# A change to a kernel

A Trainium2 kernel in raw Bass. Each change is traced through the code before it is run; then its result is given, and at the end why.

## The inputs

From the reference program:

~~~python
kernel_name = 'mk_perceiver_d2_seqx_r2_98d705'
~~~

The reference program's inputs, by name, type and shape:

~~~text
x: float32 [4, 128, 512]
ctx_1024: float32 [4, 2048, 512]
mask_1x1xSxS2_bk0: bool [1, 1, 128, 2048]
L0_xattn_Wq: float32 [512, 512]
L0_xattn_bq: float32 [512]
L0_xattn_Wk: float32 [512, 512]
L0_xattn_bk: float32 [512]
L0_xattn_Wv: float32 [512, 512]
L0_xattn_bv: float32 [512]
L0_xattn_Wo: float32 [512, 512]
L0_xattn_bo: float32 [512]
L0_attn_w_attn: float32 [512, 2056]
L0_attn_w_proj: float32 [1024, 512]
L0_attn_ln_w: float32 [64]
L0_ffn_rw1: float32 [512, 2048]
L0_ffn_rb1: float32 [2048]
L0_ffn_rw2: float32 [2048, 8]
L0_ffn_rb2: float32 [8]
L0_ffn_w1: float32 [8, 512, 2048]
L0_ffn_b1: float32 [8, 2048]
L0_ffn_w2: float32 [8, 2048, 512]
L0_ffn_b2: float32 [8, 512]
L1_xattn_Wq: float32 [512, 512]
L1_xattn_bq: float32 [512]
L1_xattn_Wk: float32 [512, 512]
L1_xattn_bk: float32 [512]
L1_xattn_Wv: float32 [512, 512]
L1_xattn_bv: float32 [512]
L1_xattn_Wo: float32 [512, 512]
L1_xattn_bo: float32 [512]
L1_xattn_gamma: float32 [512]
L1_xattn_beta: float32 [512]
L1_attn_ln_w: float32 [512]
L1_attn_ln_b: float32 [512]
L1_attn_tmk: float32 [512]
L1_attn_tmv: float32 [512]
L1_attn_tmr: float32 [512]
L1_attn_decay_w: float32 [512]
L1_attn_Wk: float32 [512, 512]
L1_attn_Wv: float32 [512, 512]
L1_attn_Wr: float32 [512, 512]
L1_attn_Wo: float32 [512, 512]
L1_ffn_router_w: float32 [512, 8]
L1_ffn_router_b: float32 [8]
L1_ffn_we_gate: float32 [8, 512, 512]
L1_ffn_we_up: float32 [8, 512, 512]
L1_ffn_we_down: float32 [8, 512, 512]
~~~

## The kernel

This version passes the check below. Parts that the changes do not touch are left out, as marked.

~~~python
from contextlib import ExitStack
import numpy as np
import concourse.bass as bass
from concourse import mybir
from concourse.alu_op_type import AluOpType as ALU
ACT = mybir.ActivationFunctionType
AX = mybir.AxisListType
F32 = mybir.dt.float32
F32R = mybir.dt.float32r
U8 = mybir.dt.uint8
U32 = mybir.dt.uint32
P = 128
D = 512
C = D // P
NB = 4
TOK = NB * P
KEYS = 2048
HEADS = 16
HD = D // HEADS
# ... lines 20 to 22 left out
QH, KVH, RD = 16, 8, 64
# ... lines 24 to 27 left out
class Mem:
# ... lines 29 to 32 left out
    def sb(self, name, shape, dt=F32):
        return self.ctx.enter_context(self.nc.sbuf_tensor(f"{self.stage}_{name}", shape, dt))
# ... lines 35 to 41 left out
class Steps:
    def __init__(self, engine, sem, turn=0, per_turn=0):
        self.engine, self.sem, self.base, self.n = engine, sem, turn * per_turn, 0
    def then(self, ins):
        self.mark(ins)
        self.engine.wait_ge(self.sem, self.base + self.n)
# ... lines 48 to 50 left out
    def wait(self):
        self.engine.wait_ge(self.sem, self.base + self.n)
def f32(ap):
    return ap.bitcast(F32)
# ... lines 55 to 58 left out
def keep_busy(pe, k, bank, n):
    for _ in range(2 * n):
        pe.matmul(bank[:, 0:2 * P], k["warm"][:, 0:P], k["warm"][:], start=True, stop=True)
# ... lines 62 to 67 left out
def measure_rows(nc, s, k, x, b, twice=False):
    s.then(nc.vector.bn_stats(k["stats"][:, b, :], x[:, b, :]))
    s.then(nc.vector.bn_aggr(k["mv"][:, b, :], k["stats"][:, b, :]))
    s.mark(nc.vector.tensor_scalar_add(k["ve"][:, 0, b:b + 1], k["mv"][:, b, 1:2], LN_EPS))
    if twice:
        s.mark(nc.vector.tensor_scalar(k["ve"][:, 1, b:b + 1], k["mv"][:, b, 1:2], 1.0 + LN_EPS, LN_EPS * LN_EPS, ALU.mult, ALU.add))
# ... lines 74 to 87 left out
def stage_constants(nc, k):
    with ExitStack() as ctx:
        m = Mem(nc, ctx, "const", k["spent"])
        filled, cut = m.sem("filled"), m.sem("cut")
# ... lines 92 to 109 left out
def after(engine, sem, n):
    if n > 0:
        engine.wait_ge(sem, n)
def stage_cross(nc, k, name, t, L, x, x_in, mask, norm, prefetch):
# ... lines 114 to 121 left out
    LAG = 2
# ... lines 123 to 127 left out
    with ExitStack() as ctx:
        m = Mem(nc, ctx, name, k["spent"])
        wk_hi, wk_lo = (m.sb(n, [P, C * D], F32R) for n in ("wk_hi", "wk_lo"))
        wv_hi, wv_lo = (tile[:, 0, :] for tile in k["home"])
# ... lines 132 to 140 left out
        part, acc = m.sb("part", [P, 2, D]), m.sb("acc", [P, 2, D])
# ... lines 142 to 169 left out
        step, gap_done, wt_done, wn_done, scaled, joined = (sem(s) for s in ("step", "gap_done", "wt_done", "wn_done", "scaled", "joined"))
        a_turned, aT_done, out_made, out_read = (sem(s) for s in ("a_turned", "aT_done", "out_made", "out_read"))
        done, acc_scaled, early_scaled, early_joined, late_joined = (sem(s) for s in ("done", "acc_scaled", "early_scaled", "early_joined", "late_joined"))
        ps = k["ps"]
        S, TB, OB, KV = ps[0:4], ps[4:6], ps[6], ps[7]
        QB = (S[2], OB, TB[1], TB[0])
        YB = (KV, KV, KV, S[3])
# ... lines 177 to 188 left out
        with nc.Block() as block:
# ... lines 190 to 227 left out
            def _(pool):
# ... lines 229 to 233 left out
                def join(g):
# ... lines 235 to 242 left out
                    for j, rows in enumerate((acc[:, b % 2, :], part[:, i % 2, :])):
                        heads = rows.rearrange("p (h d) -> p h d", h=HEADS)
# ... lines 245 to 278 left out
            def _(pe):
# ... lines 280 to 294 left out
                def project_v(g, n):
# ... lines 296 to 302 left out
                    to = TB[at] if at < LAG else KV
# ... lines 304 to 323 left out
                def scores(u):
# ... lines 325 to 330 left out
                    for i, (q_part, k_part) in enumerate(((qhi, khi), (qhi, klo), (qlo, khi))):
                        for h in range(HPT):
                            rows = slice(h * HD, (h + 1) * HD)
# ... lines 334 to 454 left out
            def _(dve):
# ... lines 456 to 491 left out
                def keep_q(c):
# ... lines 493 to 501 left out
                    nc.vector.tensor_tensor(qlo[:, c, :], qf[:, c, :], f32(qhi[:, c, :]), ALU.subtract).then_inc(q_done, 1)
# ... lines 503 to 507 left out
                def max_of(u, h):
# ... lines 509 to 518 left out
                    else:
                        nc.vector.tensor_reduce(into, S[h][:], AX.X, ALU.max, negate=True).then_inc(max_done, 1)
# ... lines 521 to 524 left out
                def keep_output(u):
# ... lines 526 to 532 left out
                    to = acc[:, b % 2, :] if i == 0 else part[:, i % 2, :]
                    dve.wait_ge(o_turned, u + 1)
                    nc.vector.tensor_copy(to[:, o * P:(o + 1) * P], OB[:, P:2 * P]).then_inc(oc_done, 1)
                def join_block(u):
# ... lines 537 to 540 left out
                    nc.vector.tensor_tensor(new.rearrange("p (h d) -> p h d", h=HPT), OB[:, P:2 * P].rearrange("p (h d) -> p h d", h=HPT),
                                            wn[:, 1, o * HPT:(o + 1) * HPT].unsqueeze(2).to_broadcast([P, HPT, HD]), ALU.mult).then_inc(oc_done, 1)
# ... lines 543 to 545 left out
                def fold_max(g):
                    b, i = g // NCH, g % NCH
                    dve.wait_ge(max_done, HPT * C * (g + 1))
                    s.wait()
# ... lines 550 to 553 left out
                    nc.vector.tensor_tensor(gap[:, 0, :], new, old, ALU.subtract).then_inc(gap_done, 1)
                    nc.vector.tensor_tensor(gap[:, 1, :], new, here, ALU.subtract).then_inc(gap_done, 1)
# ... lines 556 to 568 left out
                def finish(b):
                    dve.wait_ge(x_ready, NB)
                    dve.wait_ge(out_made, b + 1)
                    if norm:
                        nc.vector.tensor_tensor(y[b], YB[b][:], bo_row[:], ALU.add).then_inc(out_read, 1)
                    else:
                        nc.vector.tensor_tensor(x[:, b, :], x[:, b, :], YB[b][:], ALU.add).then_inc(out_read, 1)
# ... lines 576 to 651 left out
                if norm:
                    measure_out(2)
                    s.wait()
# ... lines 655 to 657 left out
                    s.wait()
# ... lines 659 to 667 left out
            def _(act):
                def split_wk():
# ... lines 670 to 673 left out
                    nc.scalar.copy(wk_hi[:], wk_raw).then_inc(wk_split, 1)
                def split_first(at):
# ... lines 676 to 678 left out
                    nc.scalar.copy(wv_hi[:, of], wv_raw[:, of]).then_inc(wv_split, FIRST)
                    for c in range(at, at + FIRST):
                        nc.scalar.copy(chi[0][:, c, :], raw[:, c, :]).then_inc(chi_done, 1)
                def high_part(g, c):
# ... lines 683 to 690 left out
                    nc.scalar.copy(chi[g % 2][:, c, :], raw[:, c, :]).then_inc(chi_done, 1)
                def deviations():
                    if x_in is not None:
                        act.wait_ge(var_done, 1)
                    nc.scalar.sqrt(std[:], row_ve).then_inc(std_done, 1)
                def keep_xT():
                    for c in (0, 1):
                        act.wait_ge(x_turned, c + 1)
                        nc.scalar.copy(xT[:, c, :], S[c][:]).then_inc(xT_done, 1)
                def high_k(g, o):
                    act.wait_ge(k_made, C * g + o + 1)
                    nc.scalar.activation(khi[:, g % 2, o, :], KV[:], ACT.Identity, bias=bk_col[:, o:o + 1]).then_inc(khi_done, 1)
                def keep_v(g, n):
# ... lines 704 to 713 left out
                    nc.scalar.copy(v[:, at % VR, :], (TB[at] if at < LAG else KV)[:]).then_inc(v_done, 1)
                def exponent(u, h):
# ... lines 716 to 721 left out
                    nc.scalar.activation(pr[:, u % 2, h, :], S[h][:], ACT.Exp, bias=nmax[:, b % 2, i, at:at + 1],
                                         scale=-1.0 if masked else 1.0,
                                         accum_out=den[:, b % 2, i, at:at + 1]).then_inc(exp_done, 1)
                def keep_turned(u, n):
                    act.wait_ge(p_turned, T4 * u + n + 1)
                    after(act, pv_made, u)
                    nc.scalar.copy(pt[:, n, :], TB[1][:]).then_inc(pt_act, 1)
                def keep_output(u):
                    act.wait_ge(pv_made, u + 1)
                    nc.scalar.copy(oT[:, u % 2, :], OB[:, 0:P]).then_inc(oT_done, 1)
# ... lines 732 to 737 left out
                def keep_a(b, half):
                    act.wait_ge(a_turned, 2 * b + half + 1)
                    after(act, out_made, b)
                    for c in (0, 1):
                        at = 2 * half + c
                        src = TB[half][:, c * P:(c + 1) * P] if b == NB - 1 else OB[:, (2 + c) * P:(3 + c) * P]
                        nc.scalar.activation(aT[:, at, :], src, ACT.Identity, bias=bv_col[:, at:at + 1]).then_inc(aT_done, 1)
# ... lines 745 to 749 left out
                deviations()
# ... lines 751 to 801 left out
def stage_retention(nc, k, t, x, x_out, slots, prefetch):
    QD, KD = QH * RD, KVH * RD
    WIDE = QD + 2 * KD + KVH
    ROT = QH + KVH
    NPJ = WIDE // D + 1
    with ExitStack() as ctx:
# ... lines 808 to 810 left out
        wp = m.sb("wp", [P, 2 * C, D])
        rot = m.sb("rot", [P, 2, RD])
        lnw = m.sb("lnw", [P, 1])
        causal = m.sb("causal", [P, P])
        upto = m.sb("upto", [P, P])
        later = m.sb("later", [P, P])
# ... lines 817 to 819 left out
        qkr = m.sb("qkr", [P, ROT, RD])
        qks = m.sb("qks", [P, ROT, RD])
        qr = m.sb("qr", [P, QH, RD])
# ... lines 823 to 829 stand in the diff
        um, ru = m.sb("um", [P, QH]), m.sb("ru", [P, QH])
# ... lines 831 to 837 stand in the diff
        S = {}
# ... lines 839 to 852 stand in the diff
                for g in (4, 2, 3):
                    n = min(D, WIDE - g * D)
                    sp.dma_start(w[:, :, (g - 2) * D:(g - 2) * D + n], t["L0_attn_w_attn"][:, :, g * D:g * D + n]).then_inc(w_in[g], 16)
                sp.dma_start(rot[:], t["rotary"]).then_inc(S["const_in"], 16)
                for i in range(P // RD):
                    sp.dma_start(lnw[i * RD:(i + 1) * RD, :], t["L0_attn_ln_w"].rearrange("(d o) -> d o", o=1),
                                 allow_slow_non_contiguous=True).then_inc(S["lnw_in"], 16)
                sp.dma_start(wp[:], t["L0_attn_w_proj"]).then_inc(S["wp_in"], 16)
                sp.wait_ge(S["zero"], 1)
                sp.dma_start(slots.rearrange("(i p) d -> p i d", p=P), zero[:].to_broadcast([P, slots.shape[0] // P, D])) \
                    .then_inc(S["zeroed"], 16)
                sp.wait_ge(S["zeroed"], 16)
                for i, src in enumerate(prefetch):
                    sp.wait_ge(S["proj"], (NB - 1) * NPJ + i + 1)
                    land_next(sp, k, i, src)
                if x_out is not None:
                    for b in range(NB):
                        sp.wait_ge(S["res"], b + 1)
                        sp.dma_start(x_out[b], x[:, b, :]).then_inc(S["stored"], 16)
                    sp.wait_ge(S["stored"], 16 * NB)
            @block.gpsimd
            def _(pool):
                clear_spent(nc, k["spent"])
                nc.gpsimd.memset(vx[:, :, :, RD:RD + 1], 1.0).then_inc(S["filled"], 1)
                nc.gpsimd.memset(zero[:], 0.0).then_inc(S["zero"], 1)
                nc.gpsimd.affine_select(out=causal[:], in_=k["ones"][:], compare_op=ALU.is_ge, fill=0.0, base=0,
                                        pattern=[[-1, P]], channel_multiplier=1).then_inc(S["filled"], 1)
                nc.gpsimd.affine_select(out=upto[:], in_=k["ones"][:], compare_op=ALU.is_ge, fill=0.0, base=0,
                                        pattern=[[1, P]], channel_multiplier=-1).then_inc(S["filled"], 1)
                nc.gpsimd.affine_select(out=later[:], in_=k["ones"][:], compare_op=ALU.is_gt, fill=0.0, base=0,
                                        pattern=[[-1, P]], channel_multiplier=1).then_inc(S["filled"], 1)
            @block.tensor
            def _(pe):
                def turn_x(b):
                    pe.wait_ge(S["xn"], b + 1)
                    for c in range(C):
                        last = pe.transpose(ps[b][:, c * P:(c + 1) * P], xn[:, b, c * P:(c + 1) * P], k["ident"][:])
# ... lines 890 to 896 stand in the diff
                        elif b == 0:
                            pe.wait_ge(w_in[g], 16)
                        else:
# ... lines 900 to 903 left out
                        if at >= 2:
                            pe.wait_ge(S["proj_read"], b * NPJ + at - 1)
                        for c in range(C):
                            last = pe.matmul(ps[5 + at % 2][:, 0:n], xT[:, b, c, :], early[g][:, c, :] if g < 2 else w[:, c, (g - 2) * D:(g - 2) * D + n],
# ... lines 908 to 914 stand in the diff
                            pe.wait_ge(S["rotated"], 3 * b + 2)
                        if i == 1:
                            pe.wait_ge(S["proj_read"], (b + 1) * NPJ)
                        if i == 2:
                            pe.wait_ge(S["rotated"], 3 * b + 3)
                            pe.wait_ge(S["qk_copied"], 3 * b + 1)
                        for j in range(4):
                            at = ((i % 2) * 4 + j) * P
# ... lines 923 to 934 stand in the diff
                    pe.wait_ge(S["xT"], NB)
                    for r in range(2):
                        for h in range(KVH):
# ... lines 938 to 940 left out
                def multiply_values(b, i):
                    pe.wait_ge(S["a_copied"], 4 * b + i + 1)
                    for h in range(4 * i, 4 * i + 4):
                        last = pe.matmul(ps[i][:, (h % 4) * (RD + 1):(h % 4 + 1) * (RD + 1)], aT[:, h, :],
                                         vx[:, b, h // 2, :], start=True, stop=True)
# ... lines 946 to 951 stand in the diff
                        if i >= 2:
                            pe.wait_ge(S["a_copied"], 4 * b + i - 1)
                        for j in range(4):
                            last = pe.transpose(ps[4 + i % 2][:, j * P:(j + 1) * P], s_abs[:, i * 4 + j, :], k["ident"][:])
                        last.then_inc(S["a_turned"], 1)
                        if b == NB - 1 and i > 0:
# ... lines 958 to 983 stand in the diff
                    turn_x(b)
                turn_qk(0)
                sum_decay(0)
                for b in range(NB):
                    scores(b)
                    if b + 1 < NB:
# ... lines 990 to 1003 stand in the diff
                def keep_xT(b):
# ... lines 1005 to 1011 stand in the diff
                    src = ps[5 + at % 2]
                    if g < 3:
                        ins = nc.scalar.copy(qk[:, g * 8:(g + 1) * 8, :], src[:].rearrange("p (h d) -> p h d", d=RD))
                    elif g == 3:
                        ins = nc.scalar.copy(vx[:, b, :, 0:RD], src[:].rearrange("p (h d) -> p h d", d=RD))
# ... lines 1017 to 1025 stand in the diff
                    for i in range(3):
                        act.wait_ge(S["qk_turned"], 3 * b + i + 1)
                        dst = (qT if i < 2 else kT)[:, (i % 2) * 4:(i % 2 + 1) * 4, :].rearrange("p h t -> p (h t)")
                        nc.scalar.copy(dst, ps[4 + i % 2][:]).then_inc(S["qk_copied"], 1)
                def decays(b):
                    for i in range(2):
                        act.wait_ge(S["decay_made"], 2 * b + i + 1)
                        nc.scalar.activation(decay[:, i * 4:(i + 1) * 4, :].rearrange("p h s -> p (h s)"), ps[6 + i][:],
                                             ACT.Exp, scale=0.5).then_inc(S["decay_exp"], 1)
                def magnitudes(b):
                    for r in range(2):
                        act.wait_ge(S["scores"], 2 * b + r + 1)
                        nc.scalar.activation(s_abs[:, r * KVH:(r + 1) * KVH, :], ps2[r][:].rearrange("p (h s) -> p h s", s=P), ACT.Abs,
                                             scale=float(RD) ** -0.5).then_inc(S["abs"], 1)
# ... lines 1040 to 1042 left out
                def keep_a_part(b, i):
                    act.wait_ge(S["a_turned"], 4 * b + i + 1)
                    nc.scalar.copy(aT[:, i * 4:(i + 1) * 4, :].rearrange("p h t -> p (h t)"), ps[4 + i % 2][:]).then_inc(S["a_copied"], 1)
# ... lines 1046 to 1048 left out
                def last_squares():
                    for i in range(4):
                        if i % 2 == 0:
                            act.wait_ge(S["r_ready"], NB + i // 2)
                        for h in range(4 * i, 4 * i + 4):
                            last = nc.scalar.activation(s_abs[:, h, :], u[:, h, :], ACT.Square, scale=ru[:, h:h + 1])
                        last.then_inc(S["squared"], 1)
                        if i > 0:
                            keep_a_part(NB - 1, i - 1)
                    keep_a_part(NB - 1, 3)
                def weigh_output(half):
# ... lines 1060 to 1072 stand in the diff
                early, final = slice(0, NB - 1), slice(NB - 1, NB)
                nc.scalar.sqrt(std[:, early], ve[:, early]).then_inc(S["std"], 1)
# ... lines 1075 to 1084 stand in the diff
                decays(0)
                for b in range(NB):
                    more = b + 1 < NB
# ... lines 1088 to 1098 stand in the diff
                        deviations(b - 1, 0, QH)
# ... lines 1100 to 1109 stand in the diff
                        keep_qk(b + 1)
# ... lines 1111 to 1119 stand in the diff
                s = Steps(dve, S["lstep"])
                def normalise(b):
                    nc.vector.tensor_scalar(xn[:, b, :], x[:, b, :], mv[:, b, 0:1], rstd[:, b:b + 1],
                                            ALU.subtract, ALU.mult).then_inc(S["xn"], 1)
                def turn_pairs(heads):
                    n = heads.stop - heads.start
                    pairs = qk[:, heads].rearrange("p h (i e) -> p h i e", e=2)
                    spairs = qks[:, heads].rearrange("p h (i e) -> p h i e", e=2)
                    sinp = rot[:, 1, :].rearrange("p (i e) -> p i e", e=2)
                    s.mark(nc.vector.tensor_tensor(qkr[:, heads], qk[:, heads], rot[:, 0:1, :].to_broadcast([P, n, RD]), ALU.mult))
                    for e in range(2):
                        sin_e = sinp[:, :, e].unsqueeze(1).to_broadcast([P, n, RD // 2])
                        s.mark(nc.vector.tensor_tensor(spairs[:, :, :, e], pairs[:, :, :, 1 - e], sin_e, ALU.mult))
                def open_gate():
# ... lines 1134 to 1146 stand in the diff
                    dve.wait_ge(S["proj_read"], 3)
                    turn_pairs(slice(0, QH))
                    dve.wait_ge(S["e_gate"], 1)
                    nc.vector.tensor_scalar_add(gate[:, 3, :], gate[:, 2, :], 1.0).then_inc(S["gate_1"], 1)
                    s.wait()
                    for r in range(2):
                        mine = slice(r * KVH, (r + 1) * KVH)
                        nc.vector.tensor_tensor(qr[:, r:QH:2, :], qkr[:, mine], qks[:, mine], ALU.add).then_inc(S["rotated"], 1)
                    cut_decay(0)
                    dve.wait_ge(S["proj_read"], 4)
                    turn_pairs(slice(QH, ROT))
                    s.wait()
# ... lines 1159 to 1188 stand in the diff
                    for r in range(2):
                        dve.wait_ge(S["abs"], 2 * b + r + 1)
                        for e in range(2):
                            heads, mine = slice(r * KVH + e, (r + 1) * KVH, 2), slice(r * KVH // 2, (r + 1) * KVH // 2)
                            s.mark(nc.vector.scalar_tensor_tensor(out=u[:, heads, :], in0=s_abs[:, heads, :], scalar=1e-30,
                                                                  in1=decay[:, mine, :], op0=ALU.add, op1=ALU.mult))
                        if b == NB - 1:
                            half = slice(r * KVH, (r + 1) * KVH)
                            s.wait()
                            s.then(nc.vector.tensor_reduce(um[:, half], u[:, half, :], AX.X, ALU.max))
                            nc.vector.reciprocal(ru[:, half], um[:, half]).then_inc(S["r_ready"], 1)
                    if b < NB - 1:
# ... lines 1201 to 1209 stand in the diff
                    for i, four, num in groups:
                        dve.wait_ge(S["num"], 4 * b + i + 1)
                        s.mark(nc.vector.reduce_sum(col[:, 0, four], num[:, :, 0:RD], AX.X))
                        s.mark(nc.vector.tensor_scalar_add(col[:, 1, four], num[:, :, RD], 1e-6))
                    s.wait()
                    s.mark(nc.vector.tensor_scalar(col[:, 2, heads], col[:, 0, heads], 1.0 / RD, None, ALU.mult))
                    s.then(nc.vector.scalar_tensor_tensor(out=col[:, 3, heads], in0=col[:, 1, heads], scalar=1e-9, in1=col[:, 1, heads],
                                                          op0=ALU.mult, op1=ALU.mult))
# ... lines 1218 to 1232 stand in the diff
                def add_output(b):
                    dve.wait_ge(S["out_made"], b + 1)
                    nc.vector.tensor_tensor(x[:, b, :], x[:, b, :], YB[b][:], ALU.add).then_inc(S["res"], 1)
# ... lines 1236 to 1241 left out
                nc.vector.tensor_scalar_add(ve[:, NB - 1:NB], mv[:, NB - 1, 1:2], LN_EPS).then_inc(S["final"], 1)
# ... lines 1243 to 1246 left out
                dve.wait_ge(S["filled"], 4)
                normalise(NB - 1)
                dve.wait_ge(S["const_in"], 16)
                rotate_first()
                for b in range(NB):
# ... lines 1252 to 1271 stand in the diff
def stage_experts(nc, k, name, t, x, x_out, xg, od, layer, prefetch, second):
    HT = HID // P if layer == 0 else C
    GR = HT // C
# ... lines 1275 to 1298 left out
    place = {block: n for n, block in enumerate(stream)}
    ps_of = k["ps"]
    with ExitStack() as ctx:
# ... lines 1302 to 1312 left out
        whi = [k["home"][0]] + [m.sb(f"whi{i + 1}", [P, n, C * D], F32R) for i, n in enumerate(sizes)]
        wlo = [k["home"][1]] + [m.sb(f"wlo{i + 1}", [P, n, C * D], F32R) for i, n in enumerate(sizes)]
# ... lines 1315 to 1345 left out
        part = ob[:, 0, :]
# ... lines 1347 to 1364 left out
        before = m.sb("before", [P, P])
# ... lines 1366 to 1373 left out
        s_ = {n: m.sem(n) for n in ("rw_in", "b_in", "wide", "folds", "xThi", "here", "late_made", "probs", "late_turned", "late_kept", "dstep", "std", "xn", "turned", "xT", "h_made", "h_read", "logits_made",
                                    "logits_kept", "logits", "gap", "e2", "filled", "cut", "taken", "seen", "ranked", "slots", "owners", "scattered",
                                    "we", "we_turned", "weT", "y_made", "y_added", "b1_more", "out", "stored", "summed", "squared", "low_slots", "late_apart", "low_prob", "late_near", "xn_hi", "xn_lo", "xT_late")}
# ... lines 1377 to 1382 left out
        hhi_done, hlo_done, out_made, out_kept = (m.sem(n) for n in ("hhi", "hlo", "out_made", "out_kept"))
# ... lines 1384 to 1387 left out
        ps = k["ps"]
        HB, TB, OB, XB = ps[0:2], ps[2:4], ps[4:6], ps[6]
# ... lines 1390 to 1393 left out
        with nc.Block() as block:
            @block.sync
            def _(sp):
# ... lines 1397 to 1457 left out
                if x_out is not None:
                    for b in range(NB):
                        sp.wait_ge(s_["out"], b + 1)
                        sp.dma_start(x_out[b], x[:, b, :]).then_inc(s_["stored"], 16)
                    sp.wait_ge(s_["stored"], 16 * NB)
            @block.gpsimd
            def _(pool):
                clear_spent(nc, k["spent"])
                nc.gpsimd.memset(rw2_wide, 0.0).then_inc(s_["filled"], 1)
                nc.gpsimd.memset(seen[:, 0, :], 0.0).then_inc(s_["cut"], 1)
                nc.gpsimd.affine_select(out=before[:], in_=k["ones"][:], compare_op=ALU.is_gt, fill=0.0, base=0,
                                        pattern=[[1, P]], channel_multiplier=-1).then_inc(s_["cut"], 1)
                for to, pattern, base in ((number[:], [[1, NE]], 0), (first_slot[:], [[P, NE]], 0),
# ... lines 1471 to 1473 left out
                    nc.gpsimd.iota(to, pattern=pattern, base=base, channel_multiplier=0,
                                   allow_small_or_imprecise_dtypes=True).then_inc(s_["cut"], 1)
                pool.wait_ge(s_["filled"], 1)
# ... lines 1477 to 1480 left out
                for b in range(NB):
                    pool.wait_ge(s_["xn_hi"], b + 1)
                    nc.gpsimd.tensor_tensor(xn_lo[:, b, :], xn[:, b, :], f32(xn_hi[:, b, :]), ALU.subtract).then_inc(s_["xn_lo"], 1)
# ... lines 1484 to 1495 left out
            def _(pe):
# ... lines 1497 to 1545 left out
                pe.wait_ge(s_["cut"], 9)
# ... lines 1547 to 1629 left out
                def turn_h(g):
# ... lines 1631 to 1635 left out
                    to = TB[g % 2] if first else TB[0]
# ... lines 1637 to 1917 left out
                nc.vector.tensor_reduce(fold[:], k["ident"][:].rearrange("p (g e) -> p e g", g=C)[:, 0:NE, :], AX.X, ALU.add) \
# ... lines 1919 to 2019 left out
                        nc.vector.tensor_tensor(k["home"][1][:, n, :], k["land"][i][:], f32(k["home"][0][:, n, :]), ALU.subtract) \
# ... lines 2021 to 2115 left out
def stage_rwkv(nc, k, t, x, x_out, prefetch):
    KINDS = 3
    with ExitStack() as ctx:
# ... lines 2119 to 2143 left out
        ps = k["ps"]
        with nc.Block() as block:
# ... lines 2146 to 2168 left out
            def _(pe):
                def flat(tile, c):
# ... lines 2171 to 2211 left out
            def _(act):
# ... lines 2213 to 2243 left out
                for b in range(NB):
                    nc.scalar.activation(z[:, b, :], x[:, b, :], ACT.Identity, bias=shift[:, b:b + 1],
                                         scale=grow[:, b:b + 1]).then_inc(s_["xz"], 1)
# ... lines 2247 to 2256 left out
            def _(dve):
                s = Steps(dve, s_["dstep"])
                def low_weights(i):
                    dve.wait_ge(s_["whi"], i + 1)
                    nc.vector.tensor_tensor(wlo[i][:], raw[i % 2], f32(whi[i][:]), ALU.subtract).then_inc(s_["wlo"], 1)
# ... lines 2262 to 2316 left out
def build(nc, t, out, stages=99):
# ... lines 2318 to 2321 left out
    with ExitStack() as ctx:
        k = {
            "ident": ctx.enter_context(nc.sbuf_tensor("ident", [P, P], F32)),
            "ones": ctx.enter_context(nc.sbuf_tensor("ones", [P, P], F32)),
            "warm": ctx.enter_context(nc.sbuf_tensor("warm", [P, 2 * P], F32R)),
            "stats": ctx.enter_context(nc.sbuf_tensor("row_stats", [P, NB, 6], F32)),
            "mv": ctx.enter_context(nc.sbuf_tensor("row_mv", [P, NB, 2], F32)),
            "ve": ctx.enter_context(nc.sbuf_tensor("row_ve", [P, 2, NB], F32)),
            "low_mean": ctx.enter_context(nc.sbuf_tensor("low_mean", [P, NB], F32)),
            "row_var": ctx.enter_context(nc.sbuf_tensor("row_var", [P, NB], F32)),
            "home": [ctx.enter_context(nc.sbuf_tensor(n, [P, 2, C * D], F32R)) for n in ("home_hi", "home_lo")],
            "land": [ctx.enter_context(nc.sbuf_tensor(f"land{i}", [P, C * D], F32)) for i in range(2)],
# ... lines 2334 to 2337 left out
            "root": ctx.enter_context(nc.sbuf_tensor("root", [P, 1], F32)),
# ... lines 2339 to 2344 left out
        rows = ctx.enter_context(nc.sbuf_tensor("rows", [P, NB, D], F32))
# ... lines 2346 to 2416 left out
~~~

## The check

Each version is built for the chip and then run in the instruction-level simulator with its race detector on. The run must end, and the outputs must be finite and agree with the reference within bounds. A version can fail by a data race, a semaphore race, a deadlock, NaN or inf, wrong values, a read of memory that it has not written, or a refusal by the build. The simulator fills memory that was never written with NaN and refuses most reads of bytes that still belong to an earlier tile.

## Change 1, to the kernel above

~~~diff
--- before.py
+++ after.py
@@ -823,7 +823,8 @@
         kr = m.sb("kr", [P, KVH, RD])
         vx = m.sb("vx", [P, NB, KVH, RD + 1])
         gate = m.sb("gate", [P, 6, KVH])
-        cut = m.sb("cut", [P, KVH, P])
+        cut_hi, cut_lo = m.sb("cut_hi", [P, KVH, P], F32R), m.sb("cut_lo", [P, KVH, P], F32R)
+        upto_r, step_hi, step_lo = m.sb("upto_r", [P, P], F32R), m.sb("step_hi", [P, KVH], F32R), m.sb("step_lo", [P, KVH])
         decay = m.sb("decay", [P, KVH, P])
         qT, kT = m.sb("qT", [P, KVH, P]), m.sb("kT", [P, KVH // 2, P])
         s_abs, u = m.sb("s_abs", [P, QH, P]), m.sb("u", [P, QH, P])
@@ -831,7 +832,8 @@
         aT = m.sb("aT", [P, QH, P])
         y, yc = m.sb("y", [P, QH, RD]), m.sb("yc", [P, QH, RD])
         col = m.sb("col", [P, 6, QH])
-        yT = m.sb("yT", [P, 2 * C, P])
+        yThi, yTlo = m.sb("yThi", [P, 2 * C, P], F32R), m.sb("yTlo", [P, 2 * C, P], F32R)
+        wphi, wplo = (tile[:].rearrange("p i (c d) -> p (i c) d", d=D) for tile in k["home"])
         mv, ve = k["mv"], k["ve"][:, 0, :]
         std, rstd = m.sb("std", [P, NB]), m.sb("rstd", [P, NB])
         zero = m.sb("zero", [P, 1, D])
@@ -839,14 +841,13 @@
         for n in ("zero", "zeroed", "const_in", "wp_in", "filled", "lstep", "fstep", "bstep", "std", "xn", "xturned", "xT", "proj", "proj_read",
                   "gate_in", "e_gate", "gate_1", "l_gate", "cut", "decay_made", "decay_exp", "rotated", "qk_turned", "qk_copied",
                   "scores", "abs", "r_ready", "squared", "a_turned", "a_copied", "num", "num_read", "yvar", "ystd", "y_ready",
-                  "y_turned", "y_copied", "lnw_in", "wp_done", "sums", "final", "out_made", "res", "stored"):
+                  "y_turned", "y_copied", "y_high", "y_low", "lnw_in", "wp_done", "wp_low", "upto_r", "sums", "final", "out_made", "res", "stored"):
             S[n] = m.sem(n)
         w_in = [m.sem(f"w_in{g}") for g in range(NPJ)]
         ps, ps2 = k["ps"], k["ps2"]
         landings = list(k["landings"])
         YB = [ps[6], ps[6], ps[6], ps[7]]
-        def order(b):
-            return (0, 4, 1, 2, 3) if b == 0 else (0, 1, 2, 3, 4)
+        ORDER = (0, 4, 1, 2, 3)
         with nc.Block() as block:
             @block.sync
             def _(sp):
@@ -890,7 +891,7 @@
                     last.then_inc(S["xturned"], 1)
                 def project(b):
                     pe.wait_ge(S["xT"], b + 1)
-                    for at, g in enumerate(order(b)):
+                    for at, g in enumerate(ORDER):
                         n = min(D, WIDE - g * D)
                         if b == 0 and g < 2:
                             pe.wait_ge(k["landed"][g], 16 * landings[g])
@@ -908,7 +909,7 @@
                                              start=(c == 0), stop=(c == C - 1))
                         last.then_inc(S["proj"], 1)
                 def turn_qk(b):
-                    after(pe, S["y_copied"], 2 * (b - 1))
+                    after(pe, S["y_low"], 2 * (b - 1))
                     for i in range(3):
                         flat = (qr if i < 2 else kr)[:].rearrange("p h d -> p (h d)")
                         if i == 0:
@@ -923,12 +924,15 @@
                             last = pe.transpose(ps[4 + i % 2][:, j * P:(j + 1) * P], flat[:, at:at + P], k["ident"][:])
                         last.then_inc(S["qk_turned"], 1)
                 def sum_decay(b):
-                    pe.wait_ge(S["cut"], b + 1)
-                    pe.wait_ge(S["filled"], 4)
+                    pe.wait_ge(S["upto_r"], 1)
                     after(pe, S["res"], b - 1)
-                    for i in range(2):
-                        pe.matmul(ps[6 + i][:], upto[:], cut[:, i * 4:(i + 1) * 4, :].rearrange("p h s -> p (h s)"),
-                                  start=True, stop=True).then_inc(S["decay_made"], 1)
+                    for n, part in enumerate((cut_hi, cut_lo)):
+                        pe.wait_ge(S["cut"], 2 * b + n + 1)
+                        for i in range(2):
+                            last = pe.matmul(ps[6 + i][:], upto_r[:], part[:, i * 4:(i + 1) * 4, :].rearrange("p h s -> p (h s)"),
+                                             start=(n == 0), stop=(n == 1))
+                            if n == 1:
+                                last.then_inc(S["decay_made"], 1)
                 def scores(b):
                     pe.wait_ge(S["qk_copied"], 3 * b + 3)
                     after(pe, S["num_read"], 4 * b)
@@ -946,6 +950,8 @@
                     last.then_inc(S["num"], 1)
                 def numerators(b):
                     for i in range(4):
+                        if b == NB - 1 and i > 0:
+                            keep_busy(pe, k, ps[7], 2)
                         pe.wait_ge(S["squared"], 4 * b + (i + 1 if b == NB - 1 else 4))
                         if i == 1 and b + 1 < NB:
                             pe.wait_ge(S["proj_read"], (b + 2) * NPJ)
@@ -958,26 +964,43 @@
                             multiply_values(b, i - 1)
                     for i in range(3 if b == NB - 1 else 0, 4):
                         multiply_values(b, i)
+                def turn_y(b, i):
+                    flat = y[:].rearrange("p h d -> p (h d)")
+                    pe.wait_ge(S["y_ready"], 2 * b + i + 1)
+                    for j in range(4):
+                        last = pe.transpose(ps[4 + i][:, j * P:(j + 1) * P], flat[:, (i * 4 + j) * P:(i * 4 + j + 1) * P], k["ident"][:])
+                    last.then_inc(S["y_turned"], 1)
+                def multiply_high(b, i):
+                    pe.wait_ge(S["wp_low"], 2)
+                    pe.wait_ge(S["y_copied"], 2 * b + i + 1)
+                    for c in range(4 * i, 4 * i + 4):
+                        pe.matmul(YB[b][:], yThi[:, c, :], wphi[:, c, :], start=(c == 0), stop=False)
+                        last = pe.matmul(YB[b][:], yThi[:, c, :], wplo[:, c, :], start=False, stop=False)
+                    if i == 1:
+                        last.then_inc(S["y_high"], 1)
+                def multiply_low(b, i):
+                    pe.wait_ge(S["y_low"], 2 * b + i + 1)
+                    for c in range(4 * i, 4 * i + 4):
+                        last = pe.matmul(YB[b][:], yTlo[:, c, :], wphi[:, c, :], start=False, stop=(c == 2 * C - 1))
+                    if i == 1:
+                        last.then_inc(S["out_made"], 1)
                 def output(b):
-                    flat = y[:].rearrange("p h d -> p (h d)")
-                    def turn_y(i):
-                        pe.wait_ge(S["y_ready"], 2 * b + i + 1)
-                        for j in range(4):
-                            last = pe.transpose(ps[4 + i][:, j * P:(j + 1) * P], flat[:, (i * 4 + j) * P:(i * 4 + j + 1) * P], k["ident"][:])
-                        last.then_inc(S["y_turned"], 1)
-                    def multiply(i):
-                        pe.wait_ge(S["wp_done"], 2 * C)
-                        pe.wait_ge(S["y_copied"], 2 * b + i + 1)
-                        for c in range(4 * i, 4 * i + 4):
-                            last = pe.matmul(YB[b][:], yT[:, c, :], wp[:, c, :], start=(c == 0), stop=(c == 2 * C - 1))
-                        return last
-                    turn_y(0)
-                    if b < NB - 1:
-                        turn_y(1)
-                    multiply(0)
-                    if b == NB - 1:
-                        turn_y(1)
-                    multiply(1).then_inc(S["out_made"], 1)
+                    turn_y(b, 0)
+                    turn_y(b, 1)
+                    multiply_high(b, 0)
+                    multiply_high(b, 1)
+                    if b == NB - 2:
+                        pe.wait_ge(S["y_low"], 2 * b + 1)
+                        turn_y(NB - 1, 0)
+                    multiply_low(b, 0)
+                    multiply_low(b, 1)
+                def last_output():
+                    b = NB - 1
+                    multiply_high(b, 0)
+                    turn_y(b, 1)
+                    multiply_low(b, 0)
+                    multiply_high(b, 1)
+                    multiply_low(b, 1)
                 turn_x(0)
                 project(0)
                 for b in range(1, NB):
@@ -990,14 +1013,14 @@
                         project(b + 1)
                     else:
                         pe.wait_ge(S["decay_exp"], 2 * NB)
-                        keep_busy(pe, k, ps[7], 13)
+                        keep_busy(pe, k, ps[7], 15)
                     numerators(b)
                     if b > 0:
                         output(b - 1)
                     if b + 1 < NB:
                         turn_qk(b + 1)
                         sum_decay(b + 1)
-                output(NB - 1)
+                last_output()
                 keep_busy(pe, k, ps[4], 8)
             @block.scalar
             def _(act):
@@ -1005,7 +1028,7 @@
                     act.wait_ge(S["xturned"], b + 1)
                     nc.scalar.copy(xT[:, b].rearrange("p c t -> p (c t)"), ps[b][:]).then_inc(S["xT"], 1)
                 def keep_projection(b, g):
-                    at = order(b).index(g)
+                    at = ORDER.index(g)
                     act.wait_ge(S["proj"], b * NPJ + at + 1)
                     if g == 0:
                         after(act, S["rotated"], 3 * b)
@@ -1017,9 +1040,10 @@
                     else:
                         ins = nc.scalar.copy(gate[:, 0, :], src[:, 0:KVH])
                     ins.then_inc(S["proj_read"], 1)
-                def gates(b):
+                def gate_exp(b):
                     act.wait_ge(S["gate_in"], b + 1)
                     nc.scalar.activation(gate[:, 2, :], gate[:, 1, :], ACT.Exp, scale=-1.0).then_inc(S["e_gate"], 1)
+                def gate_log(b):
                     act.wait_ge(S["gate_1"], b + 1)
                     nc.scalar.activation(gate[:, 4, :], gate[:, 3, :], ACT.Ln).then_inc(S["l_gate"], 1)
                 def keep_qk(b):
@@ -1060,13 +1084,15 @@
                     act.wait_ge(S["wp_in"], 16)
                     act.wait_ge(S["lnw_in"], 16 * (P // RD))
                     for c in range(half * C, (half + 1) * C):
-                        nc.scalar.activation(wp[:, c, :], wp[:, c, :], ACT.Identity, scale=lnw[:, 0:1]).then_inc(S["wp_done"], 1)
+                        nc.scalar.activation(wphi[:, c, :], wp[:, c, :], ACT.Identity, scale=lnw[:, 0:1]).then_inc(S["wp_done"], 1)
                 def deviations(b, at, n):
                     act.wait_ge(S["yvar"], b + 1 + (1 if at else 0))
                     nc.scalar.sqrt(col[:, 1, at:at + n], col[:, 2, at:at + n]).then_inc(S["ystd"], 1)
                 def keep_y_half(b, i):
                     act.wait_ge(S["y_turned"], 2 * b + i + 1)
-                    nc.scalar.copy(yT[:, i * 4:(i + 1) * 4, :].rearrange("p c t -> p (c t)"), ps[4 + i][:]).then_inc(S["y_copied"], 1)
+                    after(act, S["y_high"], b)
+                    after(act, S["y_low"], 2 * b)
+                    nc.scalar.copy(yThi[:, i * 4:(i + 1) * 4, :].rearrange("p c t -> p (c t)"), ps[4 + i][:]).then_inc(S["y_copied"], 1)
                 def keep_y(b):
                     for i in range(2):
                         keep_y_half(b, i)
@@ -1075,10 +1101,11 @@
                 keep_xT(0)
                 act.wait_ge(S["final"], 1)
                 nc.scalar.sqrt(std[:, final], ve[:, final]).then_inc(S["std"], 1)
-                for g in order(0):
+                for g in ORDER:
                     keep_projection(0, g)
                     if g == 1:
-                        gates(0)
+                        gate_exp(0)
+                        gate_log(0)
                 for b in range(1, NB):
                     keep_xT(b)
                 keep_qk(0)
@@ -1088,11 +1115,14 @@
                     magnitudes(b)
                     if more:
                         keep_projection(b + 1, 0)
+                        keep_projection(b + 1, 4)
                         if b == 0:
                             weigh_output(0)
+                        gate_exp(b + 1)
                         keep_projection(b + 1, 1)
                         if b == 0:
                             weigh_output(1)
+                        gate_log(b + 1)
                         keep_projection(b + 1, 2)
                         squares(b)
                     else:
@@ -1100,10 +1130,7 @@
                         last_squares()
                     if more:
                         keep_projection(b + 1, 3)
-                        keep_projection(b + 1, 4)
                         keep_a(b)
-                    if more:
-                        gates(b + 1)
                     if 0 < b < NB - 1:
                         keep_y(b - 1)
                     if more:
@@ -1111,9 +1138,9 @@
                         decays(b + 1)
                     if b + 2 < NB:
                         deviations(b, 0, QH)
+                deviations(NB - 1, 0, KVH)
                 keep_y(NB - 2)
-                for i in range(2):
-                    deviations(NB - 1, i * KVH, KVH)
+                deviations(NB - 1, KVH, KVH)
                 keep_y(NB - 1)
             @block.vector
             def _(dve):
@@ -1134,13 +1161,29 @@
                     s.then(nc.vector.tensor_scalar_add(gate[:, 0, :], gate[:, 0, :], 6.906768))
                     nc.vector.scalar_tensor_tensor(out=gate[:, 1, :], in0=gate[:, 0, :], scalar=-1.0, in1=gate[:, 0, :],
                                                    op0=ALU.mult, op1=ALU.max).then_inc(S["gate_in"], 1)
+                def cut_parts(b):
+                    s.then(nc.vector.tensor_copy(step_hi[:], gate[:, 5, :]))
+                    s.then(nc.vector.tensor_tensor(step_lo[:], gate[:, 5, :], f32(step_hi[:]), ALU.subtract))
+                    for to, step in ((cut_hi, f32(step_hi[:])), (cut_lo, step_lo[:])):
+                        nc.vector.tensor_tensor(to[:], later[:].unsqueeze(1).to_broadcast([P, KVH, P]),
+                                                step.unsqueeze(2).to_broadcast([P, KVH, P]), ALU.mult).then_inc(S["cut"], 1)
+                def low_weights(half):
+                    rows = slice(half * C, (half + 1) * C)
+                    dve.wait_ge(S["wp_done"], (half + 1) * C)
+                    nc.vector.scalar_tensor_tensor(out=wplo[:, rows, :], in0=wp[:, rows, :], scalar=lnw[:, 0:1], in1=f32(wphi[:, rows, :]),
+                                                   op0=ALU.mult, op1=ALU.subtract).then_inc(S["wp_low"], 1)
+                def low_y(b, i):
+                    dve.wait_ge(S["y_copied"], 2 * b + i + 1)
+                    after(dve, S["out_made"], b)
+                    nc.vector.tensor_tensor(yTlo[:, i * 4:(i + 1) * 4, :].rearrange("p c t -> p (c t)"), ps[4 + i][:],
+                                            f32(yThi[:, i * 4:(i + 1) * 4, :]).rearrange("p c t -> p (c t)"), ALU.subtract).then_inc(S["y_low"], 1)
                 def cut_decay(b):
                     dve.wait_ge(S["l_gate"], b + 1)
                     s.then(nc.vector.scalar_tensor_tensor(out=gate[:, 5, :], in0=gate[:, 0, :], scalar=0.0, in1=gate[:, 4, :],
                                                           op0=ALU.min, op1=ALU.subtract))
                     dve.wait_ge(S["filled"], 4)
-                    nc.vector.tensor_tensor(cut[:], later[:].unsqueeze(1).to_broadcast([P, KVH, P]),
-                                            gate[:, 5, :].unsqueeze(2).to_broadcast([P, KVH, P]), ALU.mult).then_inc(S["cut"], 1)
+                    nc.vector.tensor_copy(upto_r[:], upto[:]).then_inc(S["upto_r"], 1)
+                    cut_parts(0)
                 def rotate_first():
                     dve.wait_ge(S["proj_read"], 2)
                     open_gate()
@@ -1159,30 +1202,26 @@
                     halves = [tile[:, QH:ROT].rearrange("p (r j) d -> p r j d", r=2) for tile in (qkr, qks)]
                     nc.vector.tensor_tensor(kr[:].rearrange("p (j r) d -> p r j d", r=2), halves[0], halves[1], ALU.add).then_inc(S["rotated"], 1)
                 def rotate(b):
-                    dve.wait_ge(S["proj_read"], b * NPJ + 2)
+                    dve.wait_ge(S["e_gate"], b + 1)
+                    nc.vector.tensor_scalar_add(gate[:, 3, :], gate[:, 2, :], 1.0).then_inc(S["gate_1"], 1)
+                    dve.wait_ge(S["proj_read"], b * NPJ + 3)
                     turn_pairs(slice(0, QH))
                     s.wait()
                     after(dve, S["qk_turned"], 3 * b)
                     for r in range(2):
                         mine = slice(r * KVH, (r + 1) * KVH)
                         nc.vector.tensor_tensor(qr[:, r:QH:2, :], qkr[:, mine], qks[:, mine], ALU.add).then_inc(S["rotated"], 1)
-                    dve.wait_ge(S["proj_read"], b * NPJ + NPJ)
-                    s.then(nc.vector.tensor_scalar_add(gate[:, 0, :], gate[:, 0, :], 6.906768))
-                    nc.vector.scalar_tensor_tensor(out=gate[:, 1, :], in0=gate[:, 0, :], scalar=-1.0, in1=gate[:, 0, :],
-                                                   op0=ALU.mult, op1=ALU.max).then_inc(S["gate_in"], 1)
+                    dve.wait_ge(S["proj_read"], b * NPJ + 4)
                     turn_pairs(slice(QH, ROT))
                     s.wait()
                     halves = [tile[:, QH:ROT].rearrange("p (r j) d -> p r j d", r=2) for tile in (qkr, qks)]
                     nc.vector.tensor_tensor(kr[:].rearrange("p (j r) d -> p r j d", r=2), halves[0], halves[1], ALU.add).then_inc(S["rotated"], 1)
-                    dve.wait_ge(S["e_gate"], b + 1)
-                    nc.vector.tensor_scalar_add(gate[:, 3, :], gate[:, 2, :], 1.0).then_inc(S["gate_1"], 1)
-                    s.wait()
+                def cut_next(b):
                     dve.wait_ge(S["l_gate"], b + 1)
                     s.then(nc.vector.scalar_tensor_tensor(out=gate[:, 5, :], in0=gate[:, 0, :], scalar=0.0, in1=gate[:, 4, :],
                                                           op0=ALU.min, op1=ALU.subtract))
                     after(dve, S["decay_made"], 2 * b)
-                    nc.vector.tensor_tensor(cut[:], later[:].unsqueeze(1).to_broadcast([P, KVH, P]),
-                                            gate[:, 5, :].unsqueeze(2).to_broadcast([P, KVH, P]), ALU.mult).then_inc(S["cut"], 1)
+                    cut_parts(b)
                 def weigh(b):
                     dve.wait_ge(S["decay_exp"], 2 * b + 2)
                     s.then(nc.vector.tensor_tensor(decay[:], decay[:], causal[:].unsqueeze(1).to_broadcast([P, KVH, P]), ALU.mult))
@@ -1201,9 +1240,11 @@
                         s.wait()
                         s.then(nc.vector.tensor_reduce(um[:], u[:], AX.X, ALU.max))
                         s.then(nc.vector.reciprocal(ru[:], um[:]))
+                        dve.wait_ge(S["proj_read"], (b + 1) * NPJ + 2)
+                        open_gate()
                         nc.vector.tensor_tensor(u[:], u[:], ru[:].unsqueeze(2).to_broadcast([P, QH, P]), ALU.mult) \
                             .then_inc(S["r_ready"], 1)
-                def standardise(b, at, n):
+                def centre(b, at, n):
                     heads = slice(at, at + n)
                     groups = [(i, slice(i * 4, (i + 1) * 4), ps[i][:, 0:4 * (RD + 1)].rearrange("p (h d) -> p h d", h=4))
                               for i in range(at // 4, (at + n) // 4)]
@@ -1218,15 +1259,21 @@
                     for i, four, num in groups:
                         nc.vector.tensor_tensor(yc[:, four, :], num[:, :, 0:RD],
                                                 col[:, 2, four].unsqueeze(2).to_broadcast([P, 4, RD]), ALU.subtract).then_inc(S["num_read"], 1)
+                def spread(b, at, n):
+                    heads = slice(at, at + n)
                     dve.wait_ge(S["num_read"], 4 * b + (at + n) // 4)
-                    after(dve, S["y_turned"], 2 * b)
-                    s.then(nc.vector.tensor_tensor(y[:, heads, :], yc[:, heads, :], yc[:, heads, :], ALU.mult))
-                    s.then(nc.vector.reduce_sum(col[:, 4, heads], y[:, heads, :], AX.X))
+                    to = qks if b == NB - 1 else y
+                    if b < NB - 1:
+                        after(dve, S["y_turned"], 2 * b)
+                    s.then(nc.vector.tensor_tensor(to[:, heads, :], yc[:, heads, :], yc[:, heads, :], ALU.mult))
+                    s.then(nc.vector.reduce_sum(col[:, 4, heads], to[:, heads, :], AX.X))
                     nc.vector.scalar_tensor_tensor(out=col[:, 2, heads], in0=col[:, 4, heads], scalar=1.0 / RD, in1=col[:, 3, heads],
                                                    op0=ALU.mult, op1=ALU.add).then_inc(S["yvar"], 1)
                 def scale(b, at, n):
                     heads = slice(at, at + n)
                     dve.wait_ge(S["ystd"], b + 1 + (1 if at else 0))
+                    if b == NB - 1:
+                        dve.wait_ge(S["y_turned"], 2 * b - 1 + (1 if at else 0))
                     s.then(nc.vector.reciprocal(col[:, 5, heads], col[:, 1, heads]))
                     nc.vector.tensor_tensor(y[:, heads, :], yc[:, heads, :], col[:, 5, heads].unsqueeze(2).to_broadcast([P, n, RD]), ALU.mult) \
                         .then_inc(S["y_ready"], 2 * n // QH)
@@ -1252,20 +1299,35 @@
                     weigh(b)
                     if b + 1 < NB:
                         rotate(b + 1)
-                    if b + 1 < NB:
-                        standardise(b, 0, QH)
+                        cut_next(b + 1)
+                        centre(b, 0, QH)
                         if b > 0:
+                            for i in range(2):
+                                low_y(b - 1, i)
                             add_output(b - 1)
+                        spread(b, 0, QH)
+                        if b == 0:
+                            low_weights(0)
+                            low_weights(1)
                         if b + 2 < NB:
                             scale(b, 0, QH)
                 scale(NB - 2, 0, QH)
+                dve.wait_ge(S["res"], NB - 2)
+                for b in range(NB - 2):
+                    measure_rows(nc, s, k, x, b)
+                centre(NB - 1, 0, KVH)
+                spread(NB - 1, 0, KVH)
+                centre(NB - 1, KVH, KVH)
                 for i in range(2):
-                    standardise(NB - 1, i * KVH, KVH)
-                    scale(NB - 1, i * KVH, KVH)
+                    low_y(NB - 2, i)
+                scale(NB - 1, 0, KVH)
+                spread(NB - 1, KVH, KVH)
+                scale(NB - 1, KVH, KVH)
+                low_y(NB - 1, 0)
                 add_output(NB - 2)
                 dve.wait_ge(S["res"], NB - 1)
-                for b in range(NB - 1):
-                    measure_rows(nc, s, k, x, b)
+                measure_rows(nc, s, k, x, NB - 2)
+                low_y(NB - 1, 1)
                 add_output(NB - 1)
                 dve.wait_ge(S["res"], NB)
                 measure_rows(nc, s, k, x, NB - 1)
~~~

### Trace

1. Hunks in order.
 - Tiles: `cut` becomes `cut_hi`/`cut_lo` (F32R), plus `upto_r`, `step_hi`, `step_lo`.
 - `yT` becomes `yThi`/`yTlo`; `wphi`/`wplo` are views of `k["home"]`.
 - Semaphores `y_high`, `y_low`, `wp_low`, `upto_r` are added. `order(b)` becomes `ORDER = (0, 4, 1, 2, 3)` for every block.
 - PE: `project` uses ORDER; `turn_qk` waits `y_low`; `sum_decay` accumulates two parts in ps[6], ps[7]; `keep_busy` is added in `numerators` on ps[7]; the output is split into `turn_y`, `multiply_high`, `multiply_low`, `last_output` (ps[4], ps[5], YB).
 - ACT: `gates` is split; `weigh_output` writes `wphi`; `keep_y_half` writes `yThi`; the loop takes group 4 second; the tail is reordered.
 - DVE: `cut_parts`, `low_weights`, `low_y`, `cut_next` are added; `open_gate` moves into `weigh`; `standardise` is split into `centre`/`spread`; the last block squares into `qks`; the tail is reordered.

2. Decay sum. `cut_parts` writes `step_hi` and `step_lo` through `s.then`, then each product increments `cut`: values 1, 2 for b=0 and 7, 8 for b=3. PE waits `2 * b + n + 1`. The bank order is hi to ps[6], hi to ps[7], lo to ps[6], lo to ps[7], with `start=(n == 0)`. Each bank holds one group, so neither clears the other's bits. `decay_made` rises only on the lo part, and `after(dve, S["decay_made"], 2 * b)` guards the rewrite of both cut tiles. `upto_r` is written after `filled` reaches 4 and PE waits for it. Both matmul operands are F32R. Closed.

3. Gate path: can `gate[:, 0, :]` be overwritten early, now that group 4 is copied sooner? ACT writes it for b+1 after `magnitudes(b)`, and ACT has passed `decays(b)`, which waits `decay_made` 2b+2, hence `cut` 2b+2, hence the DVE read of `gate[:, 0, :]`. `open_gate` in `weigh(b)` waits `proj_read` (b+1)*5+2, reached by groups 0 and 4. Then ACT `gate_exp(b + 1)`, DVE `gate_1` in `rotate(b + 1)`, ACT `gate_log(b + 1)` follow. For b=0: `proj_read` 7, `gate_in` 2, `e_gate` 2, `gate_1` 2, `l_gate` 2. `rotate` waits +3 (groups 0, 4, 1) and +4 (group 2), which match ORDER. No cycle.

4. Output weights. ACT fills `wphi`, `wp_done` 4 then 8; `low_weights` waits 4 and 8 and fills `wplo`; PE waits `wp_low` 2. Shape: [P, 2, 2048] viewed as [P, 8, 512], eight chunks. All of it is written before the first read.

5. Output, middle blocks. For output(0) in trip 1: `turn_y` fills ps[4], ps[5]; ACT copies to `yThi`, `y_copied` 1, 2; `low_y` waits those, then reads the same banks, so ACT and DVE do not share a bank at once. It has one PSUM input, which is legal. `y_low` reaches 2; `multiply_low` runs; `out_made` 1; `add_output(0)`. `turn_qk(2)` waits `y_low` 2 before reusing ps[4], ps[5]. `keep_y_half(1, i)` waits `y_high` 1 and `y_low` 2 before rewriting `yThi`; `low_y(1, i)` waits `out_made` 1 before rewriting `yTlo`. Closed.

6. Tail. PE in output(2) waits `y_low` 5, then `turn_y(3, 0)` waits `y_ready` 7. That comes from `scale(3, 0, KVH)`, which needs `ystd` 4, from `deviations(NB - 1, 0, KVH)` ahead of `keep_y(2)`, which needs `yvar` 4 from `spread(3, 0, KVH)`, which needs only `num` 14. `low_y(2, i)` needs `y_copied` 6, which follows. Second half: `yvar` 5, `ystd` 5, `y_turned` 6, `y_ready` 8. `last_output` then meets `y_copied` 7, `y_low` 7, `y_copied` 8, `y_low` 8 in turn; DVE issues `low_y(3, 0)` before `add_output(2)`, and `out_made` 3 depends on `y_low` 6 only. No deadlock. The final `keep_busy` on ps[4] comes after PE waited `y_low` 7.

7. The new `keep_busy` on ps[7] in block 3 follows `pe.wait_ge(S["decay_exp"], 2 * NB)`, so no reader of ps[7] remains; YB[3] starts with `start=(c == 0)` later. Closed.

8. The order change has one more consumer: which code counts `proj` or `proj_read` by group? `keep_projection` uses `ORDER.index(g)`; `rotate` was updated. The sync queue was not touched:
 `sp.wait_ge(S["proj"], (NB - 1) * NPJ + i + 1)` then `land_next(sp, k, i, src)`.
 With NPJ = 5 (WIDE = 1024 + 1024 + 8 = 2056) the waits are `proj` 16 for i=0 and 17 for i=1.

9. What do those values promise in block 3? Before the change `order(3)` was (0, 1, 2, 3, 4), so 16 meant group 0 finished and 17 meant group 1 finished. Now 16 is group 0, 17 is group 4, 18 is group 1. Group 1 reads its weights by `early[g][:, c, :] if g < 2 else w[...]`, and its arrival is guarded by `pe.wait_ge(k["landed"][g], 16 * landings[g])`. So `early[0]` and `early[1]` are the landed prefetch buffers; there are two `land` tiles. The definition of `early` and the body of `land_next` are left out, but the index, the `landed` semaphore and the old wait values agree: landing i was released exactly when group i of the last block had finished.

10. Does something else order the second landing behind group 1? At `proj` 17 PE still has to wait `proj_read` 16 before group 1, then runs four matmuls over `early[1]`. SP leaves its wait at 17 and, unless an unseen line waits further, issues the DMA into landing buffer 1. The earlier SP waits (`zeroed`, `proj` 16) say nothing about group 1. The first landing, at 16, is still correct.

11. PSUM for the reordered groups: banks go by `at`, so group 4 uses ps[6] and group 1 ps[5]. The waits for blocks after the first are partly left out and cannot be settled; nothing printed contradicts them.

12. Weighing. The split arithmetic, the semaphore counts and the tail hold. The fault met is in step 9: the unchanged prefetch wait releases land[1] one group too early, so the DMA write and PE's weight reads in block 3 are unordered on every schedule. It rests on `prefetch` having a second entry, as the two landings suggest. Wrong values could follow, but the race detector should report the overlap first. The forecast is a data race.

Verdict before the run: it fails with a data race (chance of passing: 7 in 100).

### Result

The version failed with a data race.

~~~text
RaceCondition: Single-core race (core 0)
WRITE(land1) without proper synchronization with prior op READ(land1) which is PE instruction #4810, but this WRITE is only synchronized with PE instructions through #4809. The current op is SDMA packets on HWDGE queue of SP (qSPDynamicHW) engines 0,1,2,3,4,5,6,7,8,9,10,11,12,13,14,15 (#39 on engine 0).
Prior Instruction I-9401 :  PE Matmult wait:S[ret_proj_read]>=16 out=[dt.float32@bank_set+512:[[2048, 128], [1, 512]]] in=[dt.float32@land1_set:[[2048, 128], [1, 512]], dt.float32@ret_xT_set+1536:[[2048, 128], [1, 128]]] start_tensor_calc=True stop_tensor_calc=False tile_size=(128, 128) tile_position=(0, 0) 
Current Instruction I-9023 :  SP DMACopy wait:S[ret_proj]>=17 out=[dt.float32@land1_set:[[2048, 128], [512, 4], [1, 512]]] in=[dt.float32@in_L0_ffn_rw1_set+512:[[2048, 512], [1, 1], [1, 512]]] queue=qSPDynamicHW mode=Copy oob_is_err=True cce_op=AluOpType.bypass single_packet=False ant_dge_precooked=False  update:S[landed1]+=16
~~~

## Trying a fix

Step 9 found this fault. The message's write to land1 is released by `ret_proj` >= 17, and PE #4810, reading land1, is group 1's first matmul, one past #4809. The wait must follow `ORDER`: 16 for landing 0, 18 for landing 1.

~~~diff
--- before.py
+++ after.py
@@ -865,5 +865,5 @@
                 sp.wait_ge(S["zeroed"], 16)
                 for i, src in enumerate(prefetch):
-                    sp.wait_ge(S["proj"], (NB - 1) * NPJ + i + 1)
+                    sp.wait_ge(S["proj"], (NB - 1) * NPJ + ORDER.index(i) + 1)
                     land_next(sp, k, i, src)
                 if x_out is not None:
~~~

Group 1's last matmul raises `proj` to 18, so the second landing starts after all four reads of land1; the first still starts at 16. PE reaches 18 without waiting for SP's landing, so no deadlock is added. The remaining risk is a second fault hidden by the first, in the left-out waits of `project` or in the reordered tail. The printed counts there agree, so a pass is likely. Chance of passing: 87 in 100.

The patched version passed the check.

The run confirms that `ORDER.index(i) + 1` cures the race and that the reordered tail, the risk named in the forecast, hid no second fault in the simulator; the patched version was not run on a chip. The whole of change 1 stays. Only the second landing starts one group later, which its buffer needs. The forecast's left-out waits of `project` remain unread, and the printed code shows no other wait to mend.

## Why change 1 failed

The rule, from the message, is that a write must be synchronized with a prior read of the same bytes. A count of finished groups gives that order only while the awaited value cannot be reached before the reader's own end; a later value would also be safe. Before the change `order(b)` gave `(0, 1, 2, 3, 4)` for b > 0, so `i + 1` was both the landing's number and the place of the group that reads it.

A chip is exposed too: the Trainium skill's architecture overview says engines run in parallel and synchronize only through semaphores, so group 1 could multiply by partly overwritten weights (not run).

The trace in hindsight. The forecast before the first run was right. Steps 8 to 10 decided it.

Step 6 has one false phrase: "`out_made` 3 depends on `y_low` 6 only". In `output(2)` PE must also pass the `y_ready` 7 wait of `turn_y(NB - 1, 0)` before `multiply_low`. DVE issues `scale(NB - 1, 0, KVH)`, which raises it, ahead of `low_y(NB - 1, 0)`, so the conclusion of no deadlock stands.

Steps 9 and 10 rested on the unseen `early`, `land_next` and the length of `prefetch`; the message settles that land1 is group 1's weight buffer and the DMA's target. Step 11's left-out waits are settled for the simulator only, by the patched version, which keeps them.

To carry over. When a change reorders the steps that increment a counting semaphore, recompute every wait on that count in all engines' queues, including untouched ones, for which step each value now marks as finished.
